# A change to a kernel

A Trainium2 kernel in Tile for eight cores. Each change is traced through the code before it is run; then its result is given, and at the end why.

## The inputs

From the reference program:

~~~python
kernel_name = 'mk_prb_d2_jaxref_r8_cd4c79'
~~~

The reference program's inputs, by name, type and shape, before any split over the cores:

~~~text
L0_attn_x: bfloat16 [4, 512, 128]
L0_attn_Wq: bfloat16 [512, 128]
L0_attn_Wk: bfloat16 [512, 128]
L0_attn_Wv: bfloat16 [1024, 128]
L0_ffn_gate_w: bfloat16 [128, 8]
L0_ffn_gate_b: bfloat16 [8]
L0_ffn_w1: bfloat16 [8, 128, 512]
L0_ffn_b1: bfloat16 [8, 512]
L0_ffn_w2: bfloat16 [8, 512, 128]
L0_ffn_b2: bfloat16 [8, 128]
L1_attn_Wq: bfloat16 [64, 128]
L1_attn_Wk: bfloat16 [64, 128]
L1_attn_Wphi: bfloat16 [64]
L1_attn_Wy_w: bfloat16 [128, 128]
L1_attn_Wy_b: bfloat16 [128]
L1_attn_We_w: bfloat16 [128, 64]
L1_attn_We_b: bfloat16 [128]
L1_ffn_gate_w: bfloat16 [128, 8]
L1_ffn_gate_b: bfloat16 [8]
L1_ffn_w1: bfloat16 [8, 128, 256]
L1_ffn_b1: bfloat16 [8, 256]
L1_ffn_w2: bfloat16 [8, 128, 256]
L1_ffn_b2: bfloat16 [8, 256]
L1_ffn_wg: bfloat16 [8, 256, 256]
L1_ffn_bg: bfloat16 [8, 256]
L1_ffn_w3: bfloat16 [8, 256, 128]
L1_ffn_b3: bfloat16 [8, 128]
~~~

## The kernel

This version passes the check below. Parts that the changes do not touch are left out, as marked.

~~~python
from concourse import mybir, bass
from concourse.masks import make_identity, make_upper_triangular
dt = mybir.dt
A = mybir.AluOpType
F = mybir.ActivationFunctionType
X = mybir.AxisListType.X
BF = dt.bfloat16
H = dt.float16
FP = dt.float32
GROUPS = [list(range(8))]
def input_shard_spec():
    return {"L0_attn_x": (("core_a", "core_b"), None, None)}
def kernel(tc, ins, outs):
    nc = tc.nc
    out = outs[0]
    PS = bass.MemoryType.PSUM
    with (
        tc.tile_pool(name="const", bufs=1) as cp,
        tc.tile_pool(name="epool", bufs=16) as ep,
        tc.tile_pool(name="psum", bufs=8, space=PS) as pp,
        tc.tile_pool(name="work", bufs=2) as wp,
    ):
        def bank(dtype=FP):
            n = 512 if dtype == FP else 1024
            return pp.tile([128, n], dtype, name="bank", tag="bank")
        def eslot(name, dtype=BF):
            return ep.tile([128, 4096], dtype, name=name, tag="e")
        ET = mybir.EngineType
        ms = tc.manual_schedule(engines={ET.PE, ET.Activation, ET.DVE, ET.Pool, ET.SP})
        ms.__enter__()
        xs = cp.tile([128, 4, 128], BF, name="xs")
# ... lines 32 to 35 left out
        l0 = tc.alloc_tile_pool(name="l0", bufs=1)
# ... lines 37 to 44 left out
        QT = sb_[:, 0:2048].rearrange("p (t z i) -> p t z i", t=4, z=2)
        sf_ = eslot("sf_", H)
        KT = sf_[:].rearrange("p (h i) -> p h i", h=8)
# ... lines 48 to 51 left out
        S = sc_[:, 2560:3840].rearrange("p (b c) -> p b c", b=2)
# ... lines 53 to 65 left out
        gw0 = cp.tile([128, 8], BF, name="gw0")
        gw1 = cp.tile([128, 8], BF, name="gw1")
        gb0 = cp.tile([128, 8], BF, name="gb0")
        gb1 = cp.tile([128, 8], BF, name="gb1")
        nc.sync.dma_start(out=gw0[:], in_=ins["L0_ffn_gate_w"][:])
        nc.sync.dma_start(out=gb0[:], in_=ins["L0_ffn_gate_b"][:].partition_broadcast(128))
        wphi = cp.tile([128, 64], BF, name="wphi")
        nc.sync.dma_start(out=wphi[:], in_=ins["L1_attn_Wphi"][:].partition_broadcast(128))
        b1_0 = l0.tile([128, 512], BF, name="b1_0")
        b2_0 = l0.tile([80, 1024], BF, name="b2_0")
        identf = cp.tile([128, 128], FP, name="identf")
        make_identity(nc, identf[:])
        nc.gpsimd.memset(b1_0[:].bitcast(FP), 0.0)
        nc.sync.dma_start(out=b1_0[0:8, :], in_=ins["L0_ffn_b1"][:])
        nc.sync.dma_start(out=b2_0[:], in_=ins["L0_ffn_b2"][:].flatten().partition_broadcast(80))
# ... lines 81 to 84 left out
        wq1 = cp.tile([64, 128], BF, name="wq1")
        wk1 = cp.tile([64, 128], BF, name="wk1")
        wy1 = cp.tile([128, 128], BF, name="wy1")
        we1 = cp.tile([128, 64], BF, name="we1")
        yb = cp.tile([1, 2, 128], BF, name="yb")
# ... lines 90 to 92 left out
        nc.sync.dma_start(out=we1[:], in_=ins["L1_attn_We_w"][:])
        nc.sync.dma_start(out=yb[:, 0, :], in_=ins["L1_attn_Wy_b"][:].unsqueeze(0))
        nc.sync.dma_start(out=yb[:, 1, :], in_=ins["L1_attn_We_b"][:].unsqueeze(0))
        nc.sync.dma_start(out=gw1[:], in_=ins["L1_ffn_gate_w"][:])
        nc.sync.dma_start(out=gb1[:], in_=ins["L1_ffn_gate_b"][:].partition_broadcast(128))
        br = cp.tile([128, 896], BF, name="br")
        nc.gpsimd.memset(br[:].bitcast(FP), 0.0)
        nc.sync.dma_start(out=br[0:8, 0:256], in_=ins["L1_ffn_b1"][:])
        nc.sync.dma_start(out=br[0:8, 256:512], in_=ins["L1_ffn_b2"][:])
# ... lines 102 to 113 left out
        epsb = cp.tile([128, 1], FP, name="epsb")
        nc.vector.memset(epsb[:], 1e-5)
        junk = cp.tile([128, 1], FP, name="junk")
        nc.scalar.activation(junk[:], epsb[:], F.Sqrt)
        ones = cp.tile([128, 256], BF, name="ones")
        nc.vector.memset(ones[:], 1.0)
        warm = bank()
        for _ in range(18):
            nc.tensor.matmul(warm[:, 0:256], ones[:, 0:128], ones[:], start=True, stop=True)
        pid_g = nc.gpsimd.partition_id()
        h_g = pid_g % 2
        pid_v = nc.vector.partition_id()
        ident = cp.tile([128, 128], BF, name="ident")
        nc.vector.tensor_copy(out=ident[:], in_=identf[:])
        identh = cp.tile([128, 128], H, name="identh")
        nc.vector.tensor_copy(out=identh[:], in_=identf[:])
        onesf = cp.tile([128, 128], FP, name="onesf")
        nc.vector.memset(onesf[:], 1.0)
        epsr = cp.tile([64, 128], BF, name="epsr")
        nc.vector.memset(epsr[:], -1e-4)
        nc.vector.memset(QT[64:128, :, 0, :], 0.0)
        nc.vector.memset(QT[0:64, :, 1, :], 0.0)
        nc.gpsimd.memset(KTv[64:128, :, 0, :].bitcast(dt.uint32), 0x3C003C00)
        nc.gpsimd.memset(KTv[0:64, :, 1, :].bitcast(dt.uint32), 0x3C003C00)
        Va = l0.tile([128, 4, 8, 129], H, name="Va")
        nc.vector.memset(Va[:, :, :, 128:129], 1.0)
        qT = cp.tile([128, 256], BF, name="qT")
        nc.vector.memset(qT[64:128, :].bitcast(FP), 0.0)
        mask32 = cp.tile([128, 32], FP, name="mask32")
        nc.vector.tensor_reduce(out=mask32[:], in_=identf[:].rearrange("p (g k) -> p k g", g=4), axis=X, op=A.add)
        def sel(k, n, e, idn=None):
            return (ident if idn is None else idn)[0:k, e : e + 1].broadcast_to([k, n])
        def ln_stats(src, n, pool, nm):
            st = pool.tile([128, n, 6], FP, name=nm + "st")
            mv = pool.tile([128, n, 2], FP, name=nm + "mv")
            for b in range(n):
                nc.vector.bn_stats(out=st[:, b, :], in_=src(b))
            for b in range(n):
                nc.vector.bn_aggr(out=mv[:, b, :], in_=st[:, b, :])
            v = pool.tile([128, n], FP, name=nm + "v")
            nc.scalar.activation(v[:], mv[:, :, 1], F.Sqrt, bias=epsb[:])
            y = pool.tile([128, n], FP, name=nm + "y")
            nc.vector.reciprocal(out=y[:], in_=v[:])
            return mv, y
        def transposes(dst, srcs, width, eng=None, perm=0):
            idn = identh if srcs[0].dtype == H else ident
            tp = bank(srcs[0].dtype)
            for k, s in enumerate(srcs):
                nc.tensor.transpose(tp[: s.shape[1], k * width : k * width + s.shape[0]], s, idn[: s.shape[0], : s.shape[0]])
            n = len(srcs)
            src = tp[: srcs[0].shape[1], : n * width]
            if perm:
                dst = dst.rearrange("d (p t) -> d t p", t=perm)
                src = src.rearrange("d (t p) -> d t p", t=perm)
            if eng == "act":
                nc.scalar.copy(out=dst, in_=src)
            else:
                nc.vector.tensor_copy(out=dst, in_=src)
        mv0, rs0 = ln_stats(lambda b: xs[:, b, :], 4, l0, "l0")
        for b in range(4):
            nc.vector.tensor_scalar(out=xn[:, b, :], in0=xs[:, b, :], scalar1=mv0[:, b, 0:1], scalar2=rs0[:, b : b + 1], op0=A.subtract, op1=A.mult)
        transposes(wkT, [wk[:, t, :] for t in range(4)], 128, "act", 4)
        transposes(wqT, [wq[:, t, :] for t in range(4)], 128, "act", 4)
        transposes(wvT, [wv[:, t, :] for t in range(8)], 128, "act", 8)
        transposes(xnT, [xn[:, b, :] for b in range(4)], 128)
        nc.vector.tensor_copy(out=xnTo, in_=xnT[:, bass.ds((pid_v % 2) * 256, 256)])
        acc = cp.tile([128, 2, 128], FP, name="acc")
        nc.gpsimd.tensor_copy(out=acc[:], in_=xs[:, bass.ds(h_g * 2, 2), :])
        mvo = l0.tile([128, 2, 2], FP, name="mvo")
        nc.gpsimd.tensor_copy(out=mvo[:], in_=mv0[:, bass.ds(h_g * 2, 2), :])
        rso = l0.tile([128, 2], FP, name="rso")
        nc.gpsimd.tensor_copy(out=rso[:], in_=rs0[:, bass.ds(h_g * 2, 2)])
        gwf = cp.tile([128, 2, 8], FP, name="gwf")
        nc.gpsimd.tensor_copy(out=gwf[:, 0, :], in_=gw0[:])
        xnf = l0.tile([128, 2, 128], FP, name="xnf")
        for b in range(2):
            nc.gpsimd.tensor_scalar(out=xnf[:, b, :], in0=acc[:, b, :], scalar1=mvo[:, b, 0:1], scalar2=rso[:, b : b + 1], op0=A.subtract, op1=A.mult)
        nc.gpsimd.tensor_copy(out=xno, in_=xnf[:])
        u_inc = cp.tile([128, 128], BF, name="u_inc")
        make_upper_triangular(nc, u_inc[:], val=1.0, diag=True)
        win = cp.tile([1, 15], FP, name="win")
        nc.gpsimd.memset(win[:], 0.0)
        nc.gpsimd.memset(win[:, 0:7], 1.0)
        rmask = cp.tile([1, 8], FP, name="rmask")
        nc.gpsimd.tensor_copy(out=rmask[:], in_=win[:, bass.ds(7 - pid_g, 8)])
        e80 = l0.tile([128, 8], FP, name="e80")
        nc.gpsimd.iota(e80[:], pattern=[[80, 8]], base=-1, channel_multiplier=0, allow_small_or_imprecise_dtypes=True)
        u_str = cp.tile([128, 128], BF, name="u_str")
        nc.gpsimd.tensor_tensor(out=u_str[:], in0=u_inc[:], in1=ident[:], op=A.subtract)
        ind = l0.tile([128, 8, 80], BF, name="ind")
        nc.gpsimd.tensor_copy(out=ind[:], in_=ident[:, 0:8].unsqueeze(2).broadcast_to([128, 8, 80]))
        nc.gpsimd.iota(iota640, pattern=[[1, 640]], base=0, channel_multiplier=0, allow_small_or_imprecise_dtypes=True)
        ce = l0.tile([80, 8], FP, name="ce")
        nc.gpsimd.iota(ce[:], pattern=[[80, 8]], base=0, channel_multiplier=1, allow_small_or_imprecise_dtypes=True)
        dg = cp.tile([128, 64, 128], BF, name="dg")
        def build_dg(q4, w=16):
            sl = slice(q4 * w, q4 * w + w)
            nc.gpsimd.tensor_tensor(
                out=dg[:, sl, :],
                in0=ident[:].unsqueeze(1).broadcast_to([128, w, 128]),
                in1=wphi[:, sl].unsqueeze(2).broadcast_to([128, w, 128]),
                op=A.mult,
            )
        P = {}
        def k_pe(t):
            P["k", t] = bank()
            nc.tensor.matmul(P["k", t][:], wkT[:, t * 128 : t * 128 + 128], xnT, start=True, stop=True)
        def k_ev(t):
            nc.scalar.copy(out=KT[0:64, 2 * t, :], in_=P["k", t][0:64, :])
            nc.scalar.copy(out=KT[64:128, 2 * t + 1, :], in_=P["k", t][64:128, :])
        def q_pe(t2):
            ps = bank()
            P["q", t2] = ps
            for t in (2 * t2, 2 * t2 + 1):
                nc.tensor.matmul(ps[:, (t % 2) * 256 : (t % 2) * 256 + 256], wqT[:, t * 128 : t * 128 + 128], xnTo, start=True, stop=True)
        def q_ev(t2, zs=(0, 1)):
            pv = P["q", t2][:].rearrange("p (t i) -> p t i", t=2)
            for z in zs:
                nc.vector.tensor_copy(out=QT[64 * z : 64 * z + 64, 2 * t2 : 2 * t2 + 2, z, :], in_=pv[64 * z : 64 * z + 64])
        def v_pe(b, half):
            ps = bank()
            P["v", b, half] = ps
            nc.tensor.matmul(ps[:], xnT[:, b * 128 : b * 128 + 128], wvT[:, half * 512 : half * 512 + 512], start=True, stop=True)
        def v_ev(b, half, eng="act"):
            ps = P["v", b, half]
            dst, src = Va[:, b, half * 4 : half * 4 + 4, 0:128], ps[:].rearrange("p (h d) -> p h d", h=4)
            if eng == "act":
                nc.scalar.copy(out=dst, in_=src)
            else:
                nc.vector.tensor_copy(out=dst, in_=src)
        xfT0 = l0.tile([128, 256], FP, name="g0xfT")
        lg = l0.tile([128, 2, 8], FP, name="g0lg")
        def gx_pe():
            P["gx"] = bank()
            for b in range(2):
                nc.tensor.transpose(P["gx"][:, b * 128 : b * 128 + 128], xnf[:, b, :], identf[:])
        def gx_ev():
            nc.vector.tensor_copy(out=xfT0[:], in_=P["gx"][:, 0:256])
        def gl0_pe():
            P["gl"] = bank()
            for b in range(2):
                nc.tensor.matmul(P["gl"][:, b * 8 : b * 8 + 8], xfT0[:, b * 128 : b * 128 + 128], gwf[:, 0, :], start=True, stop=True)
        def gl0_ev():
            nc.vector.tensor_tensor(out=lg[:], in0=P["gl"][:, 0:16].rearrange("p (b e) -> p b e", b=2), in1=gb0[:].unsqueeze(1).broadcast_to([128, 2, 8]), op=A.add)
        def n_pe(g, k):
            h, ib = 2 * g + k // 2, k % 2
            P["n", g, k] = bank()
            nc.tensor.matmul(P["n", g, k][:], QT[:, g, h % 2, ib * 128 : ib * 128 + 128], KT[:, h, :], start=True, stop=True)
        def n_mx(g, k):
            h, ib = 2 * g + k // 2, k % 2
            nc.vector.tensor_reduce(out=mqz[:, ib, h : h + 1], in_=P["n", g, k][:], axis=X, op=A.max, negate=True)
        def m_pe(g):
            for z, r in ((0, 64), (1, 0)):
                tp = bank()
                P["m", g, z] = tp
                for ib in range(2):
                    nc.tensor.matmul(tp[r : r + 1, ib * 128 : ib * 128 + 128], mqz[:, ib, 2 * g + z : 2 * g + z + 1], identh[:], start=True, stop=True, tile_position=(0, r))
        def m_ev(g):
            nc.vector.tensor_copy(out=QT[64:65, g, 0, :], in_=P["m", g, 0][64:65, 0:256])
            nc.scalar.copy(out=QT[0:1, g, 1, :], in_=P["m", g, 1][0:1, 0:256])
        exTs = {}
        def scT(g, hs=(0, 1)):
            for hh in hs:
                h = 2 * g + hh
                exT = l0.tile([128, 4, 256], H, name="exT", tag="exT", bufs=8)
                exTs[h] = exT
                for jp in range(2):
                    ps = bank()
                    for jj in range(2):
                        jb = jp * 2 + jj
                        nc.tensor.matmul(ps[:, jj * 256 : jj * 256 + 256], KT[:, h, jb * 128 : jb * 128 + 128], QT[:, g, hh, :], start=True, stop=True)
                    nc.scalar.activation(exT[:, jp * 2 : jp * 2 + 2, :], ps[:].rearrange("p (j i) -> p j i", j=2), F.Exp)
        def av_pe(h):
            op = bank()
            P["o", h] = op
            exT = exTs.pop(h)
            for ib in range(2):
                for jb in range(4):
                    nc.tensor.matmul(op[:, ib * 129 : ib * 129 + 129], exT[:, jb, ib * 128 : ib * 128 + 128], Va[:, jb, h, :], start=jb == 0, stop=jb == 3)
        def av_ac(h):
            op = P["o", h]
            rc = l0.tile([128, 2], FP, name="rc", tag="rc", bufs=3)
            nc.vector.reciprocal(out=rc[:], in_=op[:, 0:258].rearrange("p (b d) -> p b d", b=2)[:, :, 128])
            for ib in range(2):
                nc.vector.scalar_tensor_tensor(out=acc[:, ib, :], in0=op[:, ib * 129 : ib * 129 + 128], scalar=rc[:, ib : ib + 1], in1=acc[:, ib, :], op0=A.mult, op1=A.add)
# ... lines 299 to 332 left out
        lmax = l0.tile([128, 2], FP, name="lmax")
# ... lines 334 to 338 left out
        lsh = l0.tile([128, 2, 8], FP, name="lsh")
        nc.vector.tensor_tensor(out=lsh[:], in0=lg[:], in1=lmax[:].unsqueeze(2).broadcast_to([128, 2, 8]), op=A.subtract)
        m_ev(1)
        ohf = l0.tile([128, 2, 8], BF, name="ohf")
# ... lines 343 to 354 left out
        cnt = l0.tile([1, 8], FP, name="cnt")
# ... lines 356 to 358 left out
        call = l0.tile([1, 8, 8], FP, name="call")
# ... lines 360 to 371 left out
        lex = l0.tile([128, 2, 8], FP, name="lex")
# ... lines 373 to 377 left out
        wqT1 = cp.tile([128, 64], BF, name="wqT1")
        wkT1 = cp.tile([128, 64], BF, name="wkT1")
        wyT1 = cp.tile([128, 128], BF, name="wyT1")
        weT1 = cp.tile([64, 128], BF, name="weT1")
        b1T = cp.tile([128, 2, 8], FP, name="b1T")
        tpw = bank(BF)
        wsrc = [(wq1, wqT1, 0), (wk1, wkT1, 64), (wy1, wyT1, 128), (we1, weT1, 256)]
        for w_, _, c0 in wsrc:
# ... lines 386 to 395 left out
        nc.scalar.copy(out=b1T[:], in_=tpw[:, 384:640].rearrange("p (f k) -> p f k", f=2)[:, :, 0:8])
        scT(2)
        cm = l0.tile([1, 8, 8], FP, name="cm")
        nc.vector.tensor_tensor(out=cm[:], in0=call[:], in1=rmask[:].unsqueeze(2).broadcast_to([1, 8, 8]), op=A.mult)
        n_mx(3, 1)
        pre = l0.tile([1, 8], FP, name="pre")
# ... lines 402 to 418 left out
        over = l0.tile([128, 2, 8], FP, name="over")
        idx = l0.tile([128, 2, 8], FP, name="idx")
        tt = l0.tile([128, 2], FP, name="tt")
# ... lines 422 to 456 left out
        def st_t(es, eng):
            for e in es:
                eng.tensor_scalar(out=STt[:, e, :], in0=trow, scalar1=ce[:, e : e + 1], scalar2=None, op0=A.is_equal)
# ... lines 460 to 463 left out
        def ffn1(half):
            for fb in range(4):
                ps = bank()
                nc.tensor.matmul(ps[:, 0:320], b1v[:, fb, :], ind[:].rearrange("k e c -> k (e c)")[:, half * 320 : half * 320 + 320], start=True, stop=False)
                for ee in range(4):
                    e = half * 4 + ee
                    nc.tensor.matmul(ps[:, ee * 80 : ee * 80 + 80], w1v[:, e, fb, :], xd[:, e * 80 : e * 80 + 80], start=False, stop=ee == 3)
                nc.scalar.activation(hT[:, fb, half * 320 : half * 320 + 320], ps[:, 0:320], F.Gelu_apprx_tanh)
        def ffn2(half):
            ps = bank()
            for ee in range(4):
                e = half * 4 + ee
                o = ps[0:80, ee * 128 : ee * 128 + 128]
                for fb in range(4):
                    nc.tensor.matmul(o, hT[:, fb, e * 80 : e * 80 + 80], w2v[:, e, fb, :], start=fb == 0, stop=fb == 3)
            P["y", half] = ps
        def y_ev(half):
            nc.vector.tensor_tensor(out=ye[:, half * 4 : half * 4 + 4, :], in0=P["y", half][0:80, :].rearrange("p (e d) -> p e d", e=4), in1=b2_0[:, half * 512 : half * 512 + 512].rearrange("p (e d) -> p e d", e=4), op=A.add)
        gate = l0.tile([128, 2], FP, name="gate")
# ... lines 483 to 512 left out
        for _ in range(10):
# ... lines 514 to 516 left out
        l1 = tc.alloc_tile_pool(name="l1", bufs=1)
        xf1 = cp.tile([128, 2, 128], FP, name="xf1")
        xn1 = cp.tile([128, 2, 128], BF, name="xn1")
        for b in range(2):
            nc.vector.tensor_scalar(out=xn1[:, b, :], in0=acc[:, b, :], scalar1=mv1[:, b, 0:1], scalar2=rs1[:, b : b + 1], op0=A.subtract, op1=A.mult)
        xT1 = cp.tile([128, 256], BF, name="xT1")
        transposes(xT1[:], [xn1[:, b, :] for b in range(2)], 128)
        every = wp.tile([128, 8, 256], BF, name="every", tag="ag", bufs=1)
# ... lines 525 to 528 left out
        kr0 = cp.tile([128, 64], FP, name="kr0")
        eps8 = cp.tile([128, 1], FP, name="eps8")
        nc.gpsimd.memset(eps8[:], 1e-8)
        qps = bank()
        nc.tensor.matmul(qps[0:64, 0:256], wqT1[:], xT1[:], start=True, stop=True)
        kps = bank()
        nc.tensor.matmul(kps[:, 0:64], xT1[:, 0:128], wkT1[:], start=True, stop=True)
        nc.vector.tensor_copy(out=kr0[:], in_=kps[:, 0:64])
        nc.scalar.copy(out=qT[0:64, :], in_=qps[0:64, 0:256])
        dq = nc.dram_tensor("dq", [64, 256], BF)
        nc.sync.dma_start(out=dq[:, :], in_=qT[0:64, :])
        qbc = l1.tile([128, 64, 256], BF, name="qbc")
        for a0, a1 in ((8, 16), (0, 8), (16, 32), (32, 48), (48, 64)):
            nc.sync.dma_start(out=qbc[:, a0:a1, :], in_=dq[a0:a1, :].partition_broadcast(128))
        kf = cp.tile([128, 4, 64], FP, name="kf")
        vy = cp.tile([128, 4, 129], BF, name="vy")
        nc.gpsimd.memset(vy[:, :, 128:129], 1.0)
        xTp = cp.tile([128, 256], BF, name="xTp")
        off_v = (pid_v // 2) * 512 + (1 - pid_v % 2) * 256
        KV = {}
        def kvk_pe(jb):
            src = xT1 if jb < 2 else xTp
            KV[jb] = bank()
            nc.tensor.matmul(KV[jb][:, 0:64], src[:, (jb % 2) * 128 : (jb % 2) * 128 + 128], wkT1[:], start=True, stop=True)
        def kvk(jb):
            nc.vector.tensor_scalar(out=kf[:, jb, :], in0=KV[jb][:, 0:64], scalar1=1e-8, scalar2=None, op0=A.add)
        def kvv_pe(jb):
            src = xT1 if jb < 2 else xTp
            KV[jb + 4] = bank()
            o = KV[jb + 4][:, 0:128]
            nc.tensor.matmul(o, src[:, (jb % 2) * 128 : (jb % 2) * 128 + 128], wyT1[:], start=True, stop=False)
            nc.tensor.matmul(o, ones[0:1, 0:128], yb[:, 0, :], start=False, stop=False)
            nc.tensor.matmul(o, ones[0:1, 0:128], yb[:, 1, :], start=False, stop=False)
            nc.tensor.matmul(o, epsr[:], weT1[:], start=False, stop=True)
        def kvv(jb):
            nc.vector.tensor_copy(out=vy[:, jb, 0:128], in_=KV[jb + 4][:, 0:128])
        def peer():
            nc.vector.tensor_copy(out=xTp[:], in_=every[:].rearrange("p r f -> p (r f)")[:, bass.ds(off_v, 256)])
# ... lines 567 to 570 left out
        G = {}
        def g_x():
            for b in range(2):
                nc.gpsimd.tensor_scalar(out=xf1[:, b, :], in0=acc[:, b, :], scalar1=mv1[:, b, 0:1], scalar2=rs1[:, b : b + 1], op0=A.subtract, op1=A.mult)
        xfT1 = cp.tile([128, 256], FP, name="xfT1")
        lg1 = cp.tile([128, 2, 8], FP, name="lg1")
        G["lg"] = lg1
        def gt_pe():
            G["tp"] = bank()
            for b in range(2):
                nc.tensor.transpose(G["tp"][:, b * 128 : b * 128 + 128], xf1[:, b, :], identf[:])
        def gt():
            nc.vector.tensor_copy(out=xfT1[:], in_=G["tp"][:, 0:256])
        def gl_pe():
            G["lp"] = bank()
            for b in range(2):
                nc.tensor.matmul(G["lp"][:, b * 8 : b * 8 + 8], xfT1[:, b * 128 : b * 128 + 128], gwf[:, 1, :], start=True, stop=True)
        def gl():
            nc.vector.tensor_tensor(out=lg1[:], in0=G["lp"][:, 0:16].rearrange("p (b e) -> p b e", b=2), in1=gb1[:].unsqueeze(1).broadcast_to([128, 2, 8]), op=A.add)
        top8 = cp.tile([128, 2, 8], FP, name="top8")
        p1 = cp.tile([128, 2], FP, name="p1")
        dif = cp.tile([128, 2], FP, name="dif")
        p2 = cp.tile([128, 2], FP, name="p2")
        we = cp.tile([128, 2, 8], FP, name="we")
        wm = cp.tile([128, 2, 8], FP, name="wm")
        weT = cp.tile([8, 256], BF, name="weT")
        def g_m():
            for b in range(2):
                nc.vector.max(out=top8[:, b, :], in_=G["lg"][:, b, :])
        def g_d():
            nc.vector.tensor_tensor(out=dif[:], in0=top8[:, :, 0], in1=top8[:, :, 1], op=A.subtract)
        def g_p():
            nc.vector.tensor_scalar(out=p2[:], in0=p1[:], scalar1=-0.5, scalar2=0.5, op0=A.mult, op1=A.add)
        def g_w(b):
            nc.vector.tensor_scalar(out=we[:, b, :], in0=G["lg"][:, b, :], scalar1=top8[:, b, 0:1], scalar2=p1[:, b : b + 1], op0=A.is_equal, op1=A.mult)
            nc.vector.tensor_scalar(out=wm[:, b, :], in0=G["lg"][:, b, :], scalar1=top8[:, b, 1:2], scalar2=p2[:, b : b + 1], op0=A.is_ge, op1=A.mult)
        def g_s():
            nc.vector.tensor_tensor(out=we[:], in0=we[:], in1=wm[:], op=A.add)
        def g_wt():
            tp = bank()
            for b in range(2):
                nc.tensor.transpose(tp[0:8, b * 128 : b * 128 + 128], we[:, b, :], identf[:])
            nc.vector.tensor_copy(out=weT[:], in_=tp[0:8, 0:256])
        def g_b3():
            ps = bank()
            for tb in range(2):
                nc.tensor.matmul(ps[:, tb * 128 : tb * 128 + 128], weT[:, tb * 128 : tb * 128 + 128], br[0:8, 768:896], start=True, stop=True)
            nc.vector.tensor_tensor(out=acc[:], in0=acc[:], in1=ps[:, 0:256].rearrange("p (b d) -> p b d", b=2), op=A.add)
        def a_pe(e):
            pa, pb = bank(), bank()
            G["p", e] = (pa, pb)
            for fb in range(2):
                nc.tensor.matmul(pa[:, fb * 256 : fb * 256 + 256], w1b[:, e, fb * 128 : fb * 128 + 128], xT1[:], start=True, stop=True)
            for fb in range(2):
                o = pb[:, fb * 256 : fb * 256 + 256]
                nc.tensor.matmul(o, br[:, 256 + fb * 128 : 384 + fb * 128], sel(128, 256, e), start=True, stop=False)
                nc.tensor.matmul(o, w2b[:, e, fb * 128 : fb * 128 + 128], xT1[:], start=False, stop=True)
        def a_x(e, eng="act"):
            d = ffw[:, e * 512 : e * 512 + 512]
            if eng == "act":
                nc.scalar.copy(out=d, in_=G["p", e][0][:])
            else:
                nc.vector.tensor_copy(out=d, in_=G["p", e][0][:])
        def a_z(e, fb):
            sl = slice(fb * 256, fb * 256 + 256)
            zz = ffw[:, e * 512 + fb * 256 : e * 512 + fb * 256 + 256]
            nc.vector.scalar_tensor_tensor(out=zz, in0=zz, scalar=b1T[:, fb, e : e + 1], in1=G["p", e][1][:, sl], op0=A.add, op1=A.mult)
        def b_pe(e):
            pu = bank()
            G["u", e] = pu
            z = ffw[:, e * 512 : e * 512 + 512]
            for gbk in range(2):
                o = pu[:, gbk * 256 : gbk * 256 + 256]
                nc.tensor.matmul(o, br[:, 512:768].rearrange("k (q t) -> k t q", t=2)[:, gbk, :], sel(128, 256, e), start=True, stop=False)
                for fb in range(2):
                    nc.tensor.matmul(o, wgb[:, e, fb, gbk, :], z[:, fb * 256 : fb * 256 + 256], start=False, stop=fb == 1)
        def b_act(e):
            nc.scalar.activation(ffw[:, e * 512 : e * 512 + 512], G["u", e][:], F.Silu)
        def c_pe(e):
            if e % 2 == 0:
                G["yb"] = bank()
            py = G["yb"][:, (e % 2) * 256 : (e % 2) * 256 + 256]
            G["y", e] = py
            for tb in range(2):
                for gbk in range(2):
                    nc.tensor.matmul(py[:, tb * 128 : tb * 128 + 128], ffw[:, e * 512 + gbk * 256 + tb * 128 : e * 512 + gbk * 256 + tb * 128 + 128], w3b[:, e, gbk, :], start=gbk == 0, stop=gbk == 1)
        def c_acc(e, tb):
            nc.vector.scalar_tensor_tensor(out=acc[:, tb, :], in0=G["y", e][:, tb * 128 : tb * 128 + 128], scalar=we[:, tb, e : e + 1], in1=acc[:, tb, :], op0=A.mult, op1=A.add)
        S01, S23 = bank(), bank()
        def sview(jb):
            s = S01 if jb < 2 else S23
            return s[:, (jb % 2) * 256 : (jb % 2) * 256 + 256]
        et = {}
        U = [(b, q) for q in range(4) for b in range(4)]
        NU = {v: n for n, v in enumerate(U)}
        def ev(u):
            return et[u][:].rearrange("p (a i) -> p a i", a=16)
        def y(u, share=(), fills=(), ks=range(16)):
            if u not in et:
                et[u] = eslot("et")
            jb, aq = U[u]
            fl = list(fills)
            n = 0
            for k in ks:
                a = aq * 16 + k
                p = k in share
                eng = nc.gpsimd if p else nc.vector
                eng.tensor_scalar(out=ev(u)[:, k, :], in0=qbc[:, a, :], scalar1=kf[:, jb, a : a + 1], scalar2=1e-8, op0=A.add, op1=A.max)
                if not p:
                    n += 1
                    if n % 2 == 0 and fl:
                        fl.pop(0)()
            for f in fl:
                f()
        def sq(u, k0=0, k1=16, i0=0, i1=256):
            v = ev(u)[:, k0:k1, i0:i1]
            nc.scalar.activation(v, v, F.Sqrt)
        def sc(u, k0=0, k1=16, i0=0, i1=256):
            jb, aq = U[u]
            for k in range(k0, k1):
                a = aq * 16 + k
                nc.tensor.matmul(sview(jb)[:, i0:i1], dg[:, a, :], ev(u)[:, k, i0:i1], start=(a == 0 and jb % 2 == 0), stop=a == 63, skip_group_check=True)
        SH = (4, 9, 14)
        D = 3
        L = lambda f, *a: (lambda: f(*a))
        CA = [(e, tb) for e in range(8) for tb in range(2)]
        pe_f = {
            0: [L(kvv_pe, 0), L(kvv_pe, 1), L(gt_pe)],
                3: [L(gl_pe)],
            4: [L(kvv_pe, 2), L(kvv_pe, 3), L(a_pe, 3)],
            5: [L(a_pe, 4)],
            6: [L(a_pe, 5)],
            7: [L(a_pe, 6)],
            8: [L(a_pe, 7)],
            9: [L(b_pe, e) for e in range(4)],
            10: [L(c_pe, e) for e in range(8)],
        }
        dve_f = {
            0: [L(kvv, 0), L(kvv, 1), L(gt)],
            1: [L(a_z, 0, 0), L(a_z, 0, 1)],
            2: [L(a_z, 1, 0), L(a_z, 1, 1)],
            3: [L(gl), L(g_m), L(g_d), L(a_z, 2, 0), L(a_z, 2, 1)],
            4: [L(kvv, 2), L(kvv, 3), L(a_x, 3, "dve"), L(a_z, 3, 0), L(a_z, 3, 1)],
            10: [L(g_p), L(g_w, 0), L(g_w, 1), L(g_s)] + [L(c_acc, *c) for c in CA[0:2]],
            11: [L(c_acc, *c) for c in CA[2:5]],
            12: [L(c_acc, *c) for c in CA[5:8]],
        }
        for u in range(5, 9):
            dve_f[u] = [L(a_x, u - 1, "dve"), L(a_z, u - 1, 0), L(a_z, u - 1, 1)]
        et[0] = eslot("et")
        et[1] = eslot("et")
        QB = {}
        def qb_pe(n):
            QB[n] = bank()
            for kk in range(2):
                nc.tensor.matmul(QB[n][:, kk * 256 : kk * 256 + 256], wqT1[:, 2 * n + kk : 2 * n + kk + 1].broadcast_to([128, 128]), xT1[:], start=True, stop=True)
        def y0(k, eng="dve"):
            src = QB[k // 2][:, (k % 2) * 256 : (k % 2) * 256 + 256]
            if eng == "act":
                nc.scalar.activation(ev(0)[:, k, :], src, F.Relu, bias=kr0[:, k : k + 1])
            else:
                nc.vector.tensor_scalar(out=ev(0)[:, k, :], in0=src, scalar1=kr0[:, k : k + 1], scalar2=0.0, op0=A.add, op1=A.max)
        def sq0(k0, k1):
            v = ev(0)[:, k0:k1, :]
            nc.scalar.activation(v, v, F.Sqrt, bias=eps8[:])
# ... lines 736 to 740 left out
        for k in (2, 3, 6, 7):
            y0(k, "act")
        for n in range(4, 6):
            qb_pe(n)
# ... lines 745 to 752 left out
        for k in range(12, 16):
            y0(k)
            src = QB[k // 2][:, (k % 2) * 256 : (k % 2) * 256 + 256]
            nc.vector.tensor_scalar(out=ev(1)[:, k, :], in0=src, scalar1=kf[:, 1, k : k + 1], scalar2=1e-8, op0=A.add, op1=A.max)
        a_x(0)
        sq0(12, 16)
        sq(1, 12, 16)
        a_pe(1)
        a_x(1)
        y(1, ks=range(8, 12))
        nc.vector.tensor_scalar(out=kf[:, 0, :], in0=kr0[:], scalar1=1e-8, scalar2=None, op0=A.add)
        sq(1, 8, 12)
        a_pe(2)
        a_x(2)
# ... lines 767 to 769 left out
        for jb in (2, 3):
            kvk_pe(jb)
            kvk(jb)
        y(2, SH)
        for u in range(16):
            for f in pe_f.get(u, ()):
                f()
            if u == 0:
                pass
            elif u == 1:
                sq(1, 0, 8)
            elif u < 12:
                sq(u)
            else:
                sq(u, 0, 16, 0, 128)
            if u == 9:
                for e in range(8):
                    b_act(e)
                    if e < 4:
                        b_pe(e + 4)
                nc.scalar.activation(p1[:], dif[:], F.Tanh, scale=0.5)
            if u < 12:
                sc(u)
            else:
                sc(u, 0, 16, 0, 128)
            if u + D < 16:
                y(u + D, SH, dve_f.get(u, ()))
            if u == 12:
                for c in CA[8:]:
                    c_acc(*c)
                g_wt()
            if u == 14:
                g_b3()
        fin = [cp.tile([128, 128], BF, name=f"fin{ic}") for ic in range(2)]
        EX, PO, EW = {}, {}, {}
        def ep1(ic, mid=None):
            sb = wp.tile([128, 4, 128], BF, name="sb", tag="sb")
            for jp, s in enumerate((S01, S23)):
                cp_ = nc.scalar.copy if jp and ic else nc.vector.tensor_copy
                cp_(out=sb[:, jp * 2 : jp * 2 + 2, :], in_=s[:].rearrange("p (j i) -> p j i", j=2)[:, :, ic * 128 : ic * 128 + 128])
            tp = bank(BF)
            for jb in range(4):
                nc.tensor.transpose(tp[:, jb * 128 : jb * 128 + 128], sb[:, jb, :], ident[:])
            if mid is not None:
                mid()
            nm = wp.tile([128, 1], FP, name="nm", tag="nm")
            nc.vector.tensor_reduce(out=nm[:], in_=tp[:, 0:512], axis=X, op=A.max, negate=True)
            dm = wp.tile([128, 128], BF, name="dm", tag="dm")
            nc.vector.tensor_scalar(out=dm[:], in0=ident[:], scalar1=nm[:], scalar2=None, op0=A.mult)
            return dm
        def ep2(ic, dm):
            ex = wp.tile([128, 4, 128], BF, name="ex", tag="ex")
            EX[ic] = ex
            for jb in range(4):
                nc.tensor.matmul(sview(jb)[:, ic * 128 : ic * 128 + 128], ones[:, 0:128], dm[:], start=False, stop=True, skip_group_check=True)
            for jp, s in enumerate((S01, S23)):
                nc.scalar.activation(ex[:, jp * 2 : jp * 2 + 2, :], s[:].rearrange("p (j i) -> p j i", j=2)[:, :, ic * 128 : ic * 128 + 128], F.Exp)
        def ep3(ic):
            po = bank()
            PO[ic] = po
            EW[ic] = wp.tile([128, 64], FP, name="ew", tag="ew")
            for jb in range(4):
                nc.tensor.matmul(po[:, 0:129], EX[ic][:, jb, :], vy[:, jb, :], start=jb == 0, stop=jb == 3)
        def ep4(ic, aq, late=False):
            pw = bank()
            pwv = pw[:].rearrange("p (a i) -> p a i", a=16)
            for jb in range(4):
                tv = ev(NU[jb, aq])
                for g in range(4):
                    c0 = ic * 128 + 32 * g
                    nc.tensor.matmul(pwv[32 * g : 32 * g + 32, :, :], EX[ic][:, jb, 32 * g : 32 * g + 32], tv[:, :, c0 : c0 + 32], start=jb == 0, stop=jb == 3, tile_position=(0, 32 * g))
            if late:
                return lambda: ext(ic, aq, pwv)
            return ext(ic, aq, pwv)
        def ext(ic, aq, pwv):
            tm = wp.tile([128, 16, 32], FP, name="tm", tag="tm", bufs=2)
            mk = mask32[:].unsqueeze(1).broadcast_to([128, 16, 32])
            if ic == 1 and aq == 0:
                pc = wp.tile([128, 16, 32], BF, name="pc", tag="pc", bufs=1)
                nc.scalar.copy(out=pc[:], in_=pwv)
                nc.gpsimd.tensor_tensor(out=tm[:], in0=pc[:], in1=mk, op=A.mult)
            else:
                nc.vector.tensor_tensor(out=tm[:], in0=pwv, in1=mk, op=A.mult)
            return lambda: nc.vector.tensor_reduce(out=EW[ic][:, aq * 16 : aq * 16 + 16], in_=tm[:], axis=X, op=A.add)
        outv = out[:].rearrange("n (h p b) d -> p (n h) b d", h=2, p=128)
        T = {}
        def ep5a(ic):
            tpe = bank()
            nc.tensor.transpose(tpe[0:64, 0:128], EW[ic][:], identf[:])
            ewT = wp.tile([64, 128], BF, name="ewT", tag="ewT")
            nc.vector.tensor_copy(out=ewT[:], in_=tpe[0:64, 0:128])
            T["e", ic] = ewT
        def ep5r(ic):
            rd = wp.tile([128, 1], FP, name="rd", tag="rd")
            nc.vector.tensor_scalar(out=rd[:], in0=PO[ic][:, 128:129], scalar1=1e-9, scalar2=None, op0=A.add)
            nc.vector.reciprocal(out=rd[:], in_=rd[:])
            T["r", ic] = rd
        def ep5b(ic):
            po = PO[ic]
            nc.tensor.matmul(po[:, 0:128], T["e", ic][:], weT1[:], start=False, stop=True, skip_group_check=True)
        def ep5c(ic):
            po = PO[ic]
            nc.vector.scalar_tensor_tensor(out=fin[ic][:], in0=po[:, 0:128], scalar=T["r", ic][:], in1=acc[:, ic, :], op0=A.mult, op1=A.add)
            gat = gat2[:, ic]
            with tc.collective(replica_groups=GROUPS, shared_outs=[gat], sems=1) as cc:
                (rv,) = cc.sems
                inc = cc.remote_dma_broadcast_einops(gat, fin[ic][:], remote_sem=rv, repeat="R p f -> S p R f")
                cc.wait_inc(rv, inc, acquire=[gat])
            nc.sync.dma_start(out=outv[:, :, ic, :], in_=gat)
        gat2 = wp.tile([128, 2, 8, 128], BF, name="gat", tag="ag", bufs=1)
        dm0 = ep1(0)
        for u in (12, 13):
            sq(u, 0, 16, 128, 256)
            sc(u, 0, 16, 128, 256)
        ep2(0, dm0)
        sq(14, 0, 16, 128, 256)
        ep3(0)
        ep5r(0)
        ep4(0, 0)()
        ep4(0, 1)()
        sc(14, 0, 16, 128, 256)
        sq(15, 0, 8, 128, 256)
        sq(15, 8, 16, 128, 256)
        sc(15, 0, 16, 128, 256)
        x2 = ep4(0, 2, True)
        x3 = []
        dm1 = ep1(1, lambda: x3.append(ep4(0, 3, True)))
        ep2(1, dm1)
        x2()()
        x3[0]()()
        ep3(1)
        ep5r(1)
        x0 = ep4(1, 0, True)
        ep5a(0)
        r0 = x0()
        x1 = ep4(1, 1, True)
        ep5b(0)
        ep5c(0)
        x1()()
        r0()
        ep4(1, 2)()
        ep4(1, 3)()
        ep5a(1)
        ep5b(1)
        ep5c(1)
        ms.__exit__(None, None, None)
        l1.release()
~~~

## The check

Each version is built for the chip and then run in the instruction-level simulator with its race detector on. The run must end, and the outputs must be finite and agree with the reference within bounds. A version can fail by a data race, a semaphore race, a deadlock, NaN or inf, wrong values, a read of memory that it has not written, or a refusal by the build. The simulator fills memory that was never written with NaN and refuses most reads of bytes that still belong to an earlier tile. Tile gives a tile its slot at its first write; tiles of one tag take their slots in the order in which the code first writes them, while other ready work may be reordered; a deadlock over slots is found when the kernel is built.

## Change 1, to the kernel above

~~~diff
--- before.py
+++ after.py
@@ -139,8 +139,10 @@
         nc.vector.memset(Va[:, :, :, 128:129], 1.0)
         qT = cp.tile([128, 256], BF, name="qT")
         nc.vector.memset(qT[64:128, :].bitcast(FP), 0.0)
-        mask32 = cp.tile([128, 32], FP, name="mask32")
-        nc.vector.tensor_reduce(out=mask32[:], in_=identf[:].rearrange("p (g k) -> p k g", g=4), axis=X, op=A.add)
+        mask32 = cp.tile([128, 32], BF, name="mask32")
+        maskf = cp.tile([128, 32], FP, name="maskf")
+        nc.vector.tensor_reduce(out=maskf[:], in_=identf[:].rearrange("p (g k) -> p k g", g=4), axis=X, op=A.add)
+        nc.vector.tensor_copy(out=mask32[:], in_=maskf[:])
         def sel(k, n, e, idn=None):
             return (ident if idn is None else idn)[0:k, e : e + 1].broadcast_to([k, n])
         def ln_stats(src, n, pool, nm):
@@ -661,7 +663,7 @@
             s = S01 if jb < 2 else S23
             return s[:, (jb % 2) * 256 : (jb % 2) * 256 + 256]
         et = {}
-        U = [(b, q) for q in range(4) for b in range(4)]
+        U = [(b, 0) for b in range(4)] + [(b, q) for b in range(4) for q in range(1, 4)]
         NU = {v: n for n, v in enumerate(U)}
         def ev(u):
             return et[u][:].rearrange("p (a i) -> p a i", a=16)
@@ -702,8 +704,7 @@
             6: [L(a_pe, 5)],
             7: [L(a_pe, 6)],
             8: [L(a_pe, 7)],
-            9: [L(b_pe, e) for e in range(4)],
-            10: [L(c_pe, e) for e in range(8)],
+            15: [L(b_pe, e) for e in range(4)],
         }
         dve_f = {
             0: [L(kvv, 0), L(kvv, 1), L(gt)],
@@ -711,9 +712,6 @@
             2: [L(a_z, 1, 0), L(a_z, 1, 1)],
             3: [L(gl), L(g_m), L(g_d), L(a_z, 2, 0), L(a_z, 2, 1)],
             4: [L(kvv, 2), L(kvv, 3), L(a_x, 3, "dve"), L(a_z, 3, 0), L(a_z, 3, 1)],
-            10: [L(g_p), L(g_w, 0), L(g_w, 1), L(g_s)] + [L(c_acc, *c) for c in CA[0:2]],
-            11: [L(c_acc, *c) for c in CA[2:5]],
-            12: [L(c_acc, *c) for c in CA[5:8]],
         }
         for u in range(5, 9):
             dve_f[u] = [L(a_x, u - 1, "dve"), L(a_z, u - 1, 0), L(a_z, u - 1, 1)]
@@ -782,46 +780,36 @@
                 sq(u)
             else:
                 sq(u, 0, 16, 0, 128)
-            if u == 9:
-                for e in range(8):
-                    b_act(e)
-                    if e < 4:
-                        b_pe(e + 4)
-                nc.scalar.activation(p1[:], dif[:], F.Tanh, scale=0.5)
             if u < 12:
                 sc(u)
             else:
                 sc(u, 0, 16, 0, 128)
             if u + D < 16:
                 y(u + D, SH, dve_f.get(u, ()))
-            if u == 12:
-                for c in CA[8:]:
-                    c_acc(*c)
-                g_wt()
-            if u == 14:
-                g_b3()
         fin = [cp.tile([128, 128], BF, name=f"fin{ic}") for ic in range(2)]
         EX, PO, EW = {}, {}, {}
-        def ep1(ic, mid=None):
-            sb = wp.tile([128, 4, 128], BF, name="sb", tag="sb")
-            for jp, s in enumerate((S01, S23)):
-                cp_ = nc.scalar.copy if jp and ic else nc.vector.tensor_copy
-                cp_(out=sb[:, jp * 2 : jp * 2 + 2, :], in_=s[:].rearrange("p (j i) -> p j i", j=2)[:, :, ic * 128 : ic * 128 + 128])
+        SB = [wp.tile([128, 4, 128], BF, name="sb", tag="sb") for _ in range(2)]
+        TP = {}
+        nm = wp.tile([128, 4], FP, name="nm", tag="nm", bufs=1)
+        DM = [wp.tile([128, 128], BF, name="dm", tag="dm") for _ in range(2)]
+        def ep_sb(ic, j0, j1):
+            s = S01 if j0 < 2 else S23
+            nc.vector.tensor_copy(out=SB[ic][:, j0:j1, :], in_=s[:].rearrange("p (j i) -> p j i", j=2)[:, j0 % 2 : j0 % 2 + j1 - j0, ic * 128 : ic * 128 + 128])
+        def ep_tr(ic, j0, j1):
             tp = bank(BF)
+            TP[ic, j0] = tp
+            for jb in range(j0, j1):
+                nc.tensor.transpose(tp[:, (jb - j0) * 128 : (jb - j0) * 128 + 128], SB[ic][:, jb, :], ident[:])
+        def ep_mx(ic, j0, j1, c):
+            nc.vector.tensor_reduce(out=nm[:, c : c + 1], in_=TP[ic, j0][:, 0 : (j1 - j0) * 128], axis=X, op=A.max, negate=True)
+        def ep_dm(ic, c):
+            nc.vector.tensor_scalar(out=DM[ic][:], in0=ident[:], scalar1=nm[:, c : c + 1], scalar2=None, op0=A.mult)
+        def ep_sub(ic):
             for jb in range(4):
-                nc.tensor.transpose(tp[:, jb * 128 : jb * 128 + 128], sb[:, jb, :], ident[:])
-            if mid is not None:
-                mid()
-            nm = wp.tile([128, 1], FP, name="nm", tag="nm")
-            nc.vector.tensor_reduce(out=nm[:], in_=tp[:, 0:512], axis=X, op=A.max, negate=True)
-            dm = wp.tile([128, 128], BF, name="dm", tag="dm")
-            nc.vector.tensor_scalar(out=dm[:], in0=ident[:], scalar1=nm[:], scalar2=None, op0=A.mult)
-            return dm
-        def ep2(ic, dm):
+                nc.tensor.matmul(sview(jb)[:, ic * 128 : ic * 128 + 128], ones[:, 0:128], DM[ic][:], start=False, stop=True, skip_group_check=True)
+        def ep_exp(ic):
             ex = wp.tile([128, 4, 128], BF, name="ex", tag="ex")
             EX[ic] = ex
-            for jb in range(4):
-                nc.tensor.matmul(sview(jb)[:, ic * 128 : ic * 128 + 128], ones[:, 0:128], dm[:], start=False, stop=True, skip_group_check=True)
             for jp, s in enumerate((S01, S23)):
                 nc.scalar.activation(ex[:, jp * 2 : jp * 2 + 2, :], s[:].rearrange("p (j i) -> p j i", j=2)[:, :, ic * 128 : ic * 128 + 128], F.Exp)
         def ep3(ic):
@@ -830,7 +818,7 @@
             EW[ic] = wp.tile([128, 64], FP, name="ew", tag="ew")
             for jb in range(4):
                 nc.tensor.matmul(po[:, 0:129], EX[ic][:, jb, :], vy[:, jb, :], start=jb == 0, stop=jb == 3)
-        def ep4(ic, aq, late=False):
+        def ew_pe(ic, aq):
             pw = bank()
             pwv = pw[:].rearrange("p (a i) -> p a i", a=16)
             for jb in range(4):
@@ -838,18 +826,16 @@
                 for g in range(4):
                     c0 = ic * 128 + 32 * g
                     nc.tensor.matmul(pwv[32 * g : 32 * g + 32, :, :], EX[ic][:, jb, 32 * g : 32 * g + 32], tv[:, :, c0 : c0 + 32], start=jb == 0, stop=jb == 3, tile_position=(0, 32 * g))
-            if late:
-                return lambda: ext(ic, aq, pwv)
-            return ext(ic, aq, pwv)
-        def ext(ic, aq, pwv):
-            tm = wp.tile([128, 16, 32], FP, name="tm", tag="tm", bufs=2)
-            mk = mask32[:].unsqueeze(1).broadcast_to([128, 16, 32])
-            if ic == 1 and aq == 0:
-                pc = wp.tile([128, 16, 32], BF, name="pc", tag="pc", bufs=1)
+            return pwv
+        mk = mask32[:].unsqueeze(1).broadcast_to([128, 16, 32])
+        def ext(ic, aq, pwv, how="dve"):
+            tm = wp.tile([128, 16, 32], BF, name="tm", tag="tm", bufs=3)
+            if how == "dve":
+                nc.vector.tensor_tensor(out=tm[:], in0=pwv, in1=mk, op=A.mult)
+            else:
+                pc = wp.tile([128, 16, 32], BF, name="pc", tag="pc", bufs=2)
                 nc.scalar.copy(out=pc[:], in_=pwv)
-                nc.gpsimd.tensor_tensor(out=tm[:], in0=pc[:], in1=mk, op=A.mult)
-            else:
-                nc.vector.tensor_tensor(out=tm[:], in0=pwv, in1=mk, op=A.mult)
+                (nc.gpsimd if how == "pool" else nc.vector).tensor_tensor(out=tm[:], in0=pc[:], in1=mk, op=A.mult)
             return lambda: nc.vector.tensor_reduce(out=EW[ic][:, aq * 16 : aq * 16 + 16], in_=tm[:], axis=X, op=A.add)
         outv = out[:].rearrange("n (h p b) d -> p (n h) b d", h=2, p=128)
         T = {}
@@ -877,38 +863,95 @@
                 cc.wait_inc(rv, inc, acquire=[gat])
             nc.sync.dma_start(out=outv[:, :, ic, :], in_=gat)
         gat2 = wp.tile([128, 2, 8, 128], BF, name="gat", tag="ag", bufs=1)
-        dm0 = ep1(0)
-        for u in (12, 13):
+        b_act(0)
+        nc.scalar.activation(p1[:], dif[:], F.Tanh, scale=0.5)
+        ep_sb(0, 0, 2)
+        g_p()
+        for b in range(2):
+            g_w(b)
+        g_s()
+        ep_sb(0, 2, 4)
+        ep_tr(0, 0, 4)
+        ep_mx(0, 0, 4, 0)
+        ep_dm(0, 0)
+        b_act(1)
+        b_pe(4)
+        b_act(2)
+        b_pe(5)
+        b_act(3)
+        g_wt()
+        b_pe(6)
+        b_act(4)
+        ep_sub(0)
+        b_pe(7)
+        c_pe(0)
+        c_pe(1)
+        for c in CA[0:4]:
+            c_acc(*c)
+        b_act(5)
+        b_act(6)
+        g_b3()
+        c_pe(2)
+        c_pe(3)
+        for c in CA[4:8]:
+            c_acc(*c)
+        b_act(7)
+        ep_sb(1, 0, 2)
+        ep_exp(0)
+        c_pe(4)
+        c_pe(5)
+        for c in CA[8:12]:
+            c_acc(*c)
+        sq(12, 0, 16, 128, 256)
+        c_pe(6)
+        c_pe(7)
+        for c in CA[12:16]:
+            c_acc(*c)
+        for u in (13, 14):
             sq(u, 0, 16, 128, 256)
-            sc(u, 0, 16, 128, 256)
-        ep2(0, dm0)
-        sq(14, 0, 16, 128, 256)
+        sq(15, 0, 8, 128, 256)
+        sq(15, 8, 16, 128, 256)
         ep3(0)
         ep5r(0)
-        ep4(0, 0)()
-        ep4(0, 1)()
+        w = ew_pe(0, 0)
+        ext(0, 0, w)()
+        w = ew_pe(0, 1)
+        ext(0, 1, w)()
+        sc(12, 0, 16, 128, 256)
+        w2 = ew_pe(0, 2)
+        ep_sb(1, 2, 3)
+        ep_tr(1, 0, 3)
+        ep_mx(1, 0, 3, 1)
+        ext(0, 2, w2)()
+        sc(13, 0, 16, 128, 256)
+        w3 = ew_pe(0, 3)
+        ext(0, 3, w3)()
         sc(14, 0, 16, 128, 256)
-        sq(15, 0, 8, 128, 256)
-        sq(15, 8, 16, 128, 256)
+        ep5a(0)
+        ep5b(0)
+        ep5c(0)
+        nc.scalar.activation(junk[:], epsb[:], F.Exp)
         sc(15, 0, 16, 128, 256)
-        x2 = ep4(0, 2, True)
-        x3 = []
-        dm1 = ep1(1, lambda: x3.append(ep4(0, 3, True)))
-        ep2(1, dm1)
-        x2()()
-        x3[0]()()
+        ep_sb(1, 3, 4)
+        ep_tr(1, 3, 4)
+        ep_mx(1, 3, 4, 2)
+        nc.vector.tensor_tensor(out=nm[:, 3:4], in0=nm[:, 1:2], in1=nm[:, 2:3], op=A.min)
+        ep_dm(1, 3)
+        ep_sub(1)
+        ep_exp(1)
         ep3(1)
         ep5r(1)
-        x0 = ep4(1, 0, True)
-        ep5a(0)
-        r0 = x0()
-        x1 = ep4(1, 1, True)
-        ep5b(0)
-        ep5c(0)
-        x1()()
-        r0()
-        ep4(1, 2)()
-        ep4(1, 3)()
+        w0 = ew_pe(1, 0)
+        t0 = ext(1, 0, w0, "act")
+        w1 = ew_pe(1, 1)
+        t0()
+        t1 = ext(1, 1, w1, "act")
+        w2 = ew_pe(1, 2)
+        t1()
+        t2 = ext(1, 2, w2, "act")
+        w3 = ew_pe(1, 3)
+        t2()
+        ext(1, 3, w3)()
         ep5a(1)
         ep5b(1)
         ep5c(1)
~~~

### Trace

1. The hunks in order.
 - `mask32` becomes BF, copied from a new FP `maskf`.
 - `U` is reordered: four `(b, 0)`, then `q` 1..3 for each `b`.
 - `pe_f[9]` and `pe_f[10]` go; `pe_f[15]` takes `b_pe` 0..3. `c_pe` moves behind the loop.
 - `dve_f[10..12]` lose the gate and `c_acc` entries.
 - The loop loses `b_act`, the Tanh, `g_wt` and `g_b3`.
 - `ep1`/`ep2` split into `ep_sb`, `ep_tr`, `ep_mx`, `ep_dm`, `ep_sub`, `ep_exp`, with `SB`, `DM` and a shared `nm`.
 - `ep4` becomes `ew_pe`; `tm` is BF with bufs 3, `pc` has bufs 2.
 - The tail now interleaves the expert work with the epilogue.

2. Mask. `maskf` is written by `tensor_reduce`, then copied into `mask32`. Its values are 0 and 1, exact in BF. `ext` multiplies FP PSUM `pwv` by it on VectorE: one PSUM input, one SBUF input. The PSUM page of the Trainium skill allows one PSUM tensor input. The "act" path goes through `pc` in SBUF, and "pool" is never passed. Legal.

3. Order of `U`. Does each score bank still begin with its `start`? u=0 is (0,0): `a == 0 and jb % 2 == 0` holds at k=0, on S01. u=1 is (1,0): no start, and its columns 256..511 find the bits cleared by u=0, so they overwrite. u=2 is (2,0) and starts S23; u=3 is (3,0). Middle: u=7 is (1,1), accumulating. Last: u=12 is (2,3), u=13..15 are (3,1), (3,2), (3,3). These four do columns 0:128 in the loop and 128:256 in the tail. No start falls after another block's data, so the sums are whole.

4. Are the epilogue reads complete? `ep_sb(0, 0, 2)` reads S01, finished at u=9. `ep_sb(0, 2, 4)` reads the first halves of S23, finished at u=15. `ep_sb(1, 2, 3)` reads jb=2 of the second half, after `sc(12, 0, 16, 128, 256)`. `ep_sb(1, 3, 4)` comes after `sc(15, 0, 16, 128, 256)`. `nm` columns: 0 for ic 0; 1 and 2 are negated maxima, and `A.min` into column 3 gives the negated overall maximum. Values agree.

5. PSUM slots, 8 of tag "bank". S01 and S23 stay. At u=15 `b_pe` 0..3 bring it to 6, `ep_tr(0, 0, 4)` to 7, `b_pe(4)` to 8. `b_pe(5)` needs one back: `b_act(0)` frees u0, and it stands on ScalarE before anything that needs `b_pe(5)`. `g_wt` takes another; `b_act(1)` or `ep_mx` releases one. The `yb` banks are released by `c_acc`. Banks alone make no cycle.

6. Slots of tag "e", 16 of them (`bufs=16`, each [128, 4096] BF, 8192 B). How long do the `et` tiles live? `ew_pe(0, aq)` and `ew_pe(1, aq)` read `ev(NU[jb, aq])` for every jb, and all of these stand behind the last `c_pe(7)` on TensorE. So none of `et[0]`..`et[15]` is released before the expert work ends, and all 16 slots are needed by `et` alone once `y(15)` writes. Does the expert work hold any "e" slot?

7. The definitions of `ffw`, `wgb` and `w3b` are in left-out lines. The printed lines do give their sizes: `ffw[:, e * 512 : ...]` over 8 experts is 4096 BF, 8192 B; `wgb[:, e, fb, gbk, :]` is 8·2·2·128 BF, 8192 B; `w3b[:, e, gbk, :]` is 8·2·128 BF, 4096 B. Together 20480 B. Can they lie outside the "e" pool in the version that passes?
 - "e": 16·8192 = 131072.
 - `qbc`: 64·256·2 = 32768, in `l1`.
 - const: `dg` 16384; `br` 1792; `xs`, `acc`, `xf1`, `kf`, `xfT1` 5·1024 = 5120; `vy` 1032; `identf`, `onesf`, `ones`, `yb`, `qT`, `xn1`, `xT1`, `xTp`, `weT` 9·512 = 4608; two `fin`, 512; `ident`, `identh`, `epsr`, `u_inc`, `u_str`, `wq1`, `wk1`, `wy1`, `wyT1`, `weT1`, `kr0` 11·256 = 2816; `wqT1`, `wkT1` 256. Sum 32520.
 - work: "ag" 4096, `sb` 2048, `ex` 2048, `tm` 4096, `pc` 1024, `dm`, `ew`, `ewT` 512 each. Sum 14848.
 Total 211208 B. The SBUF page of the Trainium skill gives about 208 KiB usable: less than 1,800 B remain. Even 224 KiB, 229376 B, leaves 18168 B, less than 20480. None of the printed buffers could lend its bytes: `qbc` and `dg` are read to u=15. So these operands lie in "e" slots.

8. Old timing as a check on this. At u=9 the old loop ran all `b_pe`, at u=10 all `c_pe`, and only then emitted `y(13)`. `et[0]`..`et[12]` are 13 slots, plus one each for `ffw`, `wgb`, `w3b`: 16. The old release falls exactly where `et[13]` needs a slot. This fits step 7 without proving the layout.

9. New timing. At u=10, `y(13, SH, ...)` makes `et[13]`, and its first write on VectorE (k=0; k=4, 9, 14 go to GpSimd) waits for a free "e" slot. With one to three slots held by expert operands, at the latest `et[15]` (`y(15)` at u=12) finds none.
 - `wgb` is last read by `b_pe(7)`, `ffw` and `w3b` by `c_pe(7)`; both are in the tail, and even `b_pe(0)` stands at u=15.
 - On TensorE these come after `sc(13, 0, 16, 0, 128)` and `sc(14, ...)`, which read `et[13]` and `et[14]`; `c_pe` also comes after `sc(15, 0, 16, 0, 128)`.
 - `sc(13)` waits for `sq(13)`, which waits for `y(13)`, which waits for the slot.
 - The slot waits for `c_pe(7)`, behind `sc(13)` in TensorE's order.
 `manual_schedule` names PE, Activation, DVE, Pool and SP, so the code order binds on each. Could a freed `et` break the loop? No: step 6 keeps all of them to `ew_pe`. With only one slot held, the same loop closes at `et[15]`: `sc(15)` before `c_pe(0)`.

10. Remaining places. `g_p` reads `p1` after the Tanh. `c_acc` reads `we` after `g_s`. `ext` has three `tm` slots, and each reduce is emitted before the next need. `gat2` reuses "ag" after `peer`. `w2` and `w3` are rebound only after their use. Nothing else fails.

11. Weighing. The arithmetic, masks, banks and score order hold. The one fault is the slot cycle on tag "e": moving `b_pe` and `c_pe` behind `y(13)`..`y(15)` keeps `ffw`, `w3b` and `wgb` alive while 16 `et` tiles need all 16 slots. The layout is inferred from sizes, which is the remaining doubt. The forecast is a deadlock over slots, expected to be found when the kernel is built.

Verdict before the run: it deadlocks (chance of passing: 6 in 100).

### Result

The version deadlocked.

~~~text
concourse.bass_interp.DeadlockException: Deadlock detected!
Tile et_1467 (needed by I-1472, InstTensorScalarPtr from kernel.py::680) is waiting for a slot of tag 'e' of pool 'epool' (bufs=16); all of that tag's slots are held by et_1044, et_1081, et_1117, et_1156, et_1214, et_1261, et_1306, et_1351, et_1396, et_1433, et_895, et_896, et_998, f3_166, ffw_167, fg_165.
If the tiles on a line above must be live at the same time, raise bufs= for their tag or give some of them another tag.
Core 0, ins I-1469, InstTensorScalarPtr from kernel.py::680 deadlocked waiting for instruction I-1468, InstTensorScalarPtr from kernel.py::680 to start in instruction I-1469
Core 0, ins I-1470, InstTensorScalarPtr from kernel.py::680 deadlocked waiting for instruction I-1469, InstTensorScalarPtr from kernel.py::680 to start in instruction I-1470
Core 0, ins I-1479, InstTensorScal
~~~

## Trying a fix

Step 9 of the trace found this: et_1467, needed by I-1472, is `et[13]`; thirteen `et` tiles plus f3_166, ffw_167 and fg_165 hold all 16 slots. The repair must place `b_pe`, `b_act` and `c_pe` before `y(13)`; the gate and `c_acc` stay in the tail.

~~~diff
--- before.py
+++ after.py
@@ -705,5 +705,6 @@
             7: [L(a_pe, 6)],
             8: [L(a_pe, 7)],
-            15: [L(b_pe, e) for e in range(4)],
+            9: [L(b_pe, e) for e in range(4)],
+            10: [L(c_pe, e) for e in range(8)],
         }
         dve_f = {
@@ -781,4 +782,9 @@
             else:
                 sq(u, 0, 16, 0, 128)
+            if u == 9:
+                for e in range(8):
+                    b_act(e)
+                    if e < 4:
+                        b_pe(e + 4)
             if u < 12:
                 sc(u)
@@ -864,5 +870,4 @@
             nc.sync.dma_start(out=outv[:, :, ic, :], in_=gat)
         gat2 = wp.tile([128, 2, 8, 128], BF, name="gat", tag="ag", bufs=1)
-        b_act(0)
         nc.scalar.activation(p1[:], dif[:], F.Tanh, scale=0.5)
         ep_sb(0, 0, 2)
@@ -875,35 +880,16 @@
         ep_mx(0, 0, 4, 0)
         ep_dm(0, 0)
-        b_act(1)
-        b_pe(4)
-        b_act(2)
-        b_pe(5)
-        b_act(3)
         g_wt()
-        b_pe(6)
-        b_act(4)
         ep_sub(0)
-        b_pe(7)
-        c_pe(0)
-        c_pe(1)
         for c in CA[0:4]:
             c_acc(*c)
-        b_act(5)
-        b_act(6)
         g_b3()
-        c_pe(2)
-        c_pe(3)
         for c in CA[4:8]:
             c_acc(*c)
-        b_act(7)
         ep_sb(1, 0, 2)
         ep_exp(0)
-        c_pe(4)
-        c_pe(5)
         for c in CA[8:12]:
             c_acc(*c)
         sq(12, 0, 16, 128, 256)
-        c_pe(6)
-        c_pe(7)
         for c in CA[12:16]:
             c_acc(*c)
~~~

After `c_pe(7)` at u=10 the three expert slots come free before `y(13)`, `y(14)` and `y(15)` need them. The new cost is four `yb` banks held until `c_acc` in the tail: with S01 and S23 that is 6, `ep_tr` makes 7, and `g_wt` can make 8 of 8. SBUF sizes do not change. A hidden second fault in the new tail remains the main risk. Chance of passing: 87 in 100.

The patched version passed the check.

The run confirms that issuing `b_pe`, `b_act` and `c_pe` in the loop leaves slots for the last `et` tiles, and that the new tail passes; the patched version was not run on a chip. The patch cures the fault and gives up that work's overlap with the tail. "must place" is too strong: by the code, units 13 to 15 could use spent `qbc` rows. That `b_pe` and `c_pe` read the three slots rested on left-out lines.

## Why change 1 failed

A slot returns only after its tile's last reader, and `manual_schedule` keeps that reader in its place on the tensor queue. `ew_pe` holds every `et` tile into the tail, so only the expert tiles could give slots back. Before the change every `b_pe` was issued by u=9 and every `c_pe` at u=10, ahead of `y(13)`. After it, both stand on the tensor queue behind `sc(13)`, which needs the tile that `y(13)` has no slot to write.

On a chip. The build stops while the instructions are being ordered, so no program exists and nothing reaches a chip.

The trace in hindsight. Step 9 decided it, on steps 6 and 8, which hold.

Step 7's sums recount correctly (211208 B; 18168 B left of 229376 B). Its "`qbc` and `dg` are read to u=15" is false for `qbc`: the last read is `y(15)`, issued at u=12. Its "None of the printed buffers could lend its bytes" is false too. In the version that passes, rows 0 to 15 of `qbc` are last read by `y(3)`, issued at u=0, while `b_pe(0)` is issued only at u=9, so their bytes could be lent. With the changed `U` they could be lent to the last `et` units: rows 0 to 15 are last read by `y(3)`, issued at u=0, rows 16 to 31 by `y(13)`, and rows 32 to 47 by `y(14)`, issued at u=11.

Step 7 inferred the expert tiles' pool from sizes because their definitions are left out; the message puts `ffw`, `fg` and `f3` in `e`, and that the last two are `wgb` and `w3b` is likely from their names. Step 9's "one to three slots" settles at three. Its "The slot waits for `c_pe(7)`" then likely names too late a reader: `wgb` would be released first, by `b_pe(7)`, which also stands behind `sc(13)`, so the cycle is the same. Step 10's "`gat2` reuses "ag" after `peer`" rests on an unprinted call.

To carry over. When a change moves a tile's last reader later in a manually ordered queue, count that tag's live tiles at each later first write, and check whether the reader now stands behind work that needs that write.
